# Setup phase of the graph network kernel: finer table stores, edge tables on the scalar engine, later relative targets, and rearranged scratch memory

A Trainium2 kernel in raw Bass, reviewed for correctness before it was run.

## The reference

~~~python
import numpy as np
import jax
import jax.numpy as jnp
def _softmax(x, axis=-1):
    return jax.nn.softmax(x, axis=axis)
def _gelu(x):
    return jax.nn.gelu(x, approximate=True)
def _silu(x):
    return jax.nn.silu(x)
def _sigmoid(x):
    return jax.nn.sigmoid(x)
def _layernorm(x, axis=-1, eps=1e-05):
    m = jnp.mean(x, axis=axis, keepdims=True)
    v = jnp.var(x, axis=axis, keepdims=True)
    return (x - m) / jnp.sqrt(v + eps)
def _scatter_add(tgt, idx, src, axis=0):
    return tgt.at[idx].add(src)
def _segment_sum(src, seg, n):
    return jax.ops.segment_sum(src, seg, n)
kernel_name = 'mk_gnn_resnorm_d2_gnn_r8_68098b'
def setup_inputs(seed: int=0):
    np.random.seed(seed)
    _w = jnp.asarray
    def _rec_inputs():
        import jax
        import jax.numpy as jnp
        _gk = jax.random.key(seed)
        x = -8.776e-05 + 1 * jax.random.normal(jax.random.fold_in(_gk, 1), (6250, 512), jnp.float32)
        src = jax.random.randint(jax.random.fold_in(_gk, 2), (100000,), 0, 6250, jnp.int32)
        dst = jnp.minimum((6250 * jax.random.uniform(jax.random.fold_in(_gk, 3), (100000,)) ** 2.0).astype(jnp.int32), 49999)
        _o = jnp.argsort(dst, stable=True)
        src = src[_o]
        dst = dst[_o]
        return (x, src, dst)
    x, src, dst = _rec_inputs()
    def _L0_gnn_setup():
        import jax, jax.numpy as jnp
        import numpy as np
        def _gcn_conv(x, edge_index, W, b):
            N = x.shape[0]
            loops = jnp.arange(N, dtype=edge_index.dtype)
            src = jnp.concatenate([edge_index[0], loops])
            dst = jnp.concatenate([edge_index[1], loops])
            deg = jax.ops.segment_sum(jnp.ones_like(dst, dtype=x.dtype), dst, num_segments=N)
            dinv = jnp.where(deg > 0, jax.lax.rsqrt(deg), 0.0)
            norm = dinv[src] * dinv[dst]
            xw = x @ W
            msgs = norm[:, None] * xw[src]
            out = jax.ops.segment_sum(msgs, dst, num_segments=N)
            return out + b
        key = jax.random.key(seed)
        ks = jax.random.split(key, 8)
        N, E = (1250, 20000)
        IN, OUT, TC = (512, 512, 256)
        x = jax.random.normal(ks[0], (N, IN), dtype=jnp.float32)
        t_emb = jax.random.normal(ks[1], (TC,), dtype=jnp.float32)
        edge_index = jax.random.randint(ks[2], (2, E), 0, N, dtype=jnp.int64)
        W = jax.random.normal(ks[3], (IN, OUT), dtype=jnp.float32) / np.sqrt(IN)
        b = jnp.zeros((OUT,), dtype=jnp.float32)
        Wt = jax.random.normal(ks[4], (TC, OUT), dtype=jnp.float32) / np.sqrt(TC)
        bt = jnp.zeros((OUT,), dtype=jnp.float32)
        return {'x': x, 't_emb': t_emb, 'edge_index': edge_index, 'W': W, 'b': b, 'Wt': Wt, 'bt': bt}
    _L0_gnn_all = _L0_gnn_setup()
    _L0_gnn_in = {k: v for k, v in _L0_gnn_all.items() if k in ('t_emb', 'W', 'b', 'Wt', 'bt')}
    del _L0_gnn_all
    def _L1_gnn_setup():
        import jax, jax.numpy as jnp
        import numpy as np
        N_NODES = 6250
        N_EDGES = 100000
        D_IN = 512
        D_OUT = 512
        def sage_conv(x, src, dst, Wl, Wr, b, num_nodes):
            msg = x[src]
            summed = jax.ops.segment_sum(msg, dst, num_segments=num_nodes)
            cnt = jax.ops.segment_sum(jnp.ones((src.shape[0],), dtype=x.dtype), dst, num_segments=num_nodes)
            mean = summed / jnp.maximum(cnt, 1.0)[:, None]
            return mean @ Wl.T + x @ Wr.T + b
        key = jax.random.key(seed)
        ks = jax.random.split(key, 8)
        s = 1.0 / np.sqrt(D_IN)
        x = jax.random.normal(ks[0], (N_NODES, D_IN), dtype=jnp.float32)
        edge_index = jax.random.randint(ks[1], (2, N_EDGES), 0, N_NODES, dtype=jnp.int64)
        Wl1 = jax.random.normal(ks[2], (D_OUT, D_IN), dtype=jnp.float32) * s
        Wr1 = jax.random.normal(ks[3], (D_OUT, D_IN), dtype=jnp.float32) * s
        b1 = jnp.zeros((D_OUT,), dtype=jnp.float32)
        Wl2 = jax.random.normal(ks[4], (D_IN, D_OUT), dtype=jnp.float32) * s
        Wr2 = jax.random.normal(ks[5], (D_IN, D_OUT), dtype=jnp.float32) * s
        b2 = jnp.zeros((D_IN,), dtype=jnp.float32)
        return {'x': x, 'edge_index': edge_index, 'Wl1': Wl1, 'Wr1': Wr1, 'b1': b1, 'Wl2': Wl2, 'Wr2': Wr2, 'b2': b2}
    _L1_gnn_all = _L1_gnn_setup()
    _L1_gnn_in = {k: v for k, v in _L1_gnn_all.items() if k in ('Wl1', 'Wr1', 'b1', 'Wl2', 'Wr2', 'b2')}
    del _L1_gnn_all
    return {'x': x, 'src': src, 'dst': dst, 'L0_gnn_t_emb': _L0_gnn_in['t_emb'], 'L0_gnn_W': _L0_gnn_in['W'], 'L0_gnn_b': _L0_gnn_in['b'], 'L0_gnn_Wt': _L0_gnn_in['Wt'], 'L0_gnn_bt': _L0_gnn_in['bt'], 'L1_gnn_Wl1': _L1_gnn_in['Wl1'], 'L1_gnn_Wr1': _L1_gnn_in['Wr1'], 'L1_gnn_b1': _L1_gnn_in['b1'], 'L1_gnn_Wl2': _L1_gnn_in['Wl2'], 'L1_gnn_Wr2': _L1_gnn_in['Wr2'], 'L1_gnn_b2': _L1_gnn_in['b2']}
def reference(x, src, dst, L0_gnn_t_emb, L0_gnn_W, L0_gnn_b, L0_gnn_Wt, L0_gnn_bt, L1_gnn_Wl1, L1_gnn_Wr1, L1_gnn_b1, L1_gnn_Wl2, L1_gnn_Wr2, L1_gnn_b2):
    import jax
    import jax.numpy as jnp
    def _L0_gnn_ref(x, t_emb, edge_index, W, b, Wt, bt):
        import jax, jax.numpy as jnp
        import numpy as np
        def _gcn_conv(x, edge_index, W, b):
            N = x.shape[0]
            loops = jnp.arange(N, dtype=edge_index.dtype)
            src = jnp.concatenate([edge_index[0], loops])
            dst = jnp.concatenate([edge_index[1], loops])
            deg = jax.ops.segment_sum(jnp.ones_like(dst, dtype=x.dtype), dst, num_segments=N)
            dinv = jnp.where(deg > 0, jax.lax.rsqrt(deg), 0.0)
            norm = dinv[src] * dinv[dst]
            xw = x @ W
            msgs = norm[:, None] * xw[src]
            out = jax.ops.segment_sum(msgs, dst, num_segments=N)
            return out + b
        h = _gcn_conv(x, edge_index, W, b)
        time_emb = t_emb @ Wt + bt
        return h + time_emb
    def _L1_gnn_ref(x, edge_index, Wl1, Wr1, b1, Wl2, Wr2, b2):
        import jax, jax.numpy as jnp
        import numpy as np
        N_NODES = 6250
        N_EDGES = 100000
        D_IN = 512
        D_OUT = 512
        def sage_conv(x, src, dst, Wl, Wr, b, num_nodes):
            msg = x[src]
            summed = jax.ops.segment_sum(msg, dst, num_segments=num_nodes)
            cnt = jax.ops.segment_sum(jnp.ones((src.shape[0],), dtype=x.dtype), dst, num_segments=num_nodes)
            mean = summed / jnp.maximum(cnt, 1.0)[:, None]
            return mean @ Wl.T + x @ Wr.T + b
        src, dst = (edge_index[0], edge_index[1])
        n = x.shape[0]
        h = sage_conv(x, src, dst, Wl1, Wr1, b1, n)
        h = jax.nn.relu(h)
        return sage_conv(h, src, dst, Wl2, Wr2, b2, n)
    edge_index = jnp.stack([src, dst])
    x = _layernorm(x + _L0_gnn_ref(x, L0_gnn_t_emb, edge_index, L0_gnn_W, L0_gnn_b, L0_gnn_Wt, L0_gnn_bt), axis=-1)
    x = _layernorm(x + _L1_gnn_ref(x, edge_index, L1_gnn_Wl1, L1_gnn_Wr1, L1_gnn_b1, L1_gnn_Wl2, L1_gnn_Wr2, L1_gnn_b2), axis=-1)
    return x
_drawn_inputs = setup_inputs
def setup_inputs(seed=0):
    import zlib
    import numpy as np
    out = dict(_drawn_inputs(seed))
    spreads = {'L0_gnn_b': (0.0, 0.1),
     'L0_gnn_bt': (0.0, 0.1),
     'L1_gnn_b1': (0.0, 0.1),
     'L1_gnn_b2': (0.0, 0.1)}
    factors = {}
    for name, (base, spread) in spreads.items():
        noise = np.random.default_rng([zlib.crc32(name.encode()), seed]).standard_normal(out[name].shape)
        drawn = base * np.exp(spread * noise) if base else spread * noise
        out[name] = jnp.asarray(drawn.astype(out[name].dtype))
    for name, factor in factors.items():
        out[name] = (out[name] * factor).astype(out[name].dtype)
    return out
~~~

## The kernel before

This version passed the check below.

Parts that the change does not touch are left out, as marked.

~~~python
import concourse.bass as bass
from concourse import mybir
from contextlib import ExitStack
def gnn_resnorm(nc, x, src, dst, t_emb, w0, b0, wt, bt, wl1t, wr1t, b1, wl2t, wr2t, b2, out):
    fp32, f32r, bf16 = mybir.dt.float32, mybir.dt.float32r, mybir.dt.bfloat16
    i32, i16 = mybir.dt.int32, mybir.dt.int16
    ALU, ACT = mybir.AluOpType, mybir.ActivationFunctionType
    N, D = x.shape
    E = src.shape[0]
    P = 128
    T = -(-N // P)
    TAIL = N - (T - 1) * P
    KD = D // P
    KE = t_emb.shape[0] // P
    EPS = 1e-5
    TILE_BITS = 63
    assert T + 1 <= TILE_BITS
    CH = 2
    GROUP = CH * P
    SLOTS = 10
    HR = 5
    REAL = -(-E // GROUP)
    NG = REAL + 1
    NBLK = REAL // SLOTS
    TAIL_GROUP = NBLK * SLOTS
    assert REAL == TAIL_GROUP + 1 and NBLK % 2 == 1
    PLANES = 3
    NC = NG * CH
    QC = 7
    CQ = NC // QC
    NW = TAIL_GROUP // HR
    SB = -(-NG // P)
    PR = 2
    SORT_GAP = 6500
    FIN_LAG = 3
    DEV_LAG = FIN_LAG + 1
    NORM_LAG = DEV_LAG + 1
    STORE_LAG = NORM_LAG + 1
    ENDS = T - FIN_LAG - 1
    assert STORE_LAG == FIN_LAG + 3 and ENDS == T - 4
    NL = 3
    EC = -(-E // P)
    TWOS = [(t, min(2, T // 7 - t % (T // 7))) for t in range(T) if t % (T // 7) % 2 == 0]
    HB = 34
    EPAD = NG * GROUP
    NB, BT = 7, T // 7
    assert EC % HB == 0 and NB * BT == T and EC // HB % 2 == 1
    assert CQ * QC == NC and CQ <= P and EPAD > P * EC
    ctx = ExitStack()
    with ctx:
        def sb(name, shape, dt, scope=ctx):
            return scope.enter_context(nc.sbuf_tensor(name, shape, dt))
        def pb(name, shape, dt):
            return ctx.enter_context(nc.psum_tensor(name, shape, dt))
        def sem(name):
            return ctx.enter_context(nc.semaphore(name))
        src_rows = nc.dram_tensor("src_rows", [NG, GROUP], i32, kind="Internal").ap()
        dst_rows = nc.dram_tensor("dst_rows", [NG, GROUP], i32, kind="Internal").ap()
        tables = [nc.dram_tensor(f"table{n}", [(T + (n == 0)) * P, PLANES * D], bf16, kind="Internal").ap() for n in range(NL)]
        rows32 = [nc.dram_tensor(f"rows32_{n}", [(T + 3) * P, D], fp32, kind="Internal").ap() for n in range(1, NL)]
        X = sb("X", [P, T, D], fp32)
        idx_tab = sb("idx_tab", [P, (NBLK + 1) * SLOTS * CH], fp32)
        dst_tab = sb("dst_tab", [P, NC], i16)
        dst_end = sb("dst_end", [P, CH], fp32)
        tile_base = sb("tile_base", [P, T + 1], fp32)
        ended = sb("ended", [1, 1 + NG], i32)
# ... lines 67 to 79 left out
        root = sb("root", [P, T], fp32)
        sqsum = sb("sqsum", [P, T], fp32)
        eps = sb("eps", [P, 1], fp32)
        unsorted = sb("unsorted", [1, 8], i32)
        idx_ring = sb("idx_ring", [P, 2 * SLOTS * CH], i32)
        early = ExitStack()
        dst_nat = sb("dst_nat", [P, EC], i32, early)
# ... lines 87 to 92 left out
        oh_hi = sb("oh_hi", [P, 2, T, HB], bf16, early)
        dst_next = sb("dst_next", [P, EC], i32, early)
        next_hi_i = sb("next_hi_i", [P, EC], i32, early)
        next_hi = sb("next_hi", [P, EC], bf16, early)
        falls = sb("falls", [P, EC], bf16, early)
        fall_sum = sb("fall_sum", [P, 1], fp32, early)
        hpad = sb("hpad", [1, EPAD - E], i32, early)
        early.close()
        mid = ExitStack()
        stage = sb("stage", [P, 2, BT, PLANES, D], bf16, mid)
        left_of = sb("left_of", [P, 2, 2, D], fp32, mid)
        cnt = sb("cnt", [P, T], fp32, mid)
        n_t = sb("n_t", [P, T], fp32, mid)
        end_t = sb("end_t", [P, T], fp32, mid)
        grp_f = sb("grp_f", [P, 2, T], fp32, mid)
        grp_i = sb("grp_i", [P, 2, T], i32, mid)
        grp_s = sb("grp_s", [P, 2, T], i32, mid)
        end_g = sb("end_g", [P, T], fp32, mid)
        iota_t = sb("iota_t", [P, T + 1], fp32, mid)
        iota_s = sb("iota_s", [P, SB], fp32, mid)
        pick = sb("pick", [P, SB + 1, T], fp32, mid)
        ended_s = sb("ended_s", [P, SB], fp32, mid)
        ended_w = sb("ended_w", [P, 1], fp32, mid)
        rooted_w = sb("rooted_w", [P, 2], fp32, mid)
        win_last = sb("win_last", [P, 1], fp32, mid)
        src_nat = sb("src_nat", [P, QC, P], i32, mid)
        drow_nat = sb("drow_nat", [P, QC, P], i32, mid)
        src_f = sb("src_f", [P, QC, P], fp32, mid)
        drow_f = sb("drow_f", [P, QC, P], fp32, mid)
        late_wt = sb("late_wt", [P, KE, D], fp32, mid)
        tcol = sb("tcol", [P, KE, 2], fp32, mid)
        bin_row = sb("bin_row", [P, D], fp32, mid)
        ended_h = sb("ended_h", [P, 1], fp32, mid)
        ended_f = sb("ended_f", [P, SB * P], fp32, mid)
        rel_f = sb("rel_f", [P, NC], fp32, mid)
        dst_f = sb("dst_f", [P, NC], fp32, mid)
        mid.close()
        oh = sb("oh", [P, SLOTS, CH, P], bf16)
        oh_next = sb("oh_next", [P, CH, P], bf16)
        W = sb("W", [P, 2, KD, D], fp32)
        selfbuf = sb("selfbuf", [P, PLANES * D // 2], fp32)
        planes = sb("planes", [P, PLANES * D], bf16)
        agg = sb("agg", [P, D], fp32)
        selfT = sb("selfT", [P, D], fp32)
        aggT = sb("aggT", [P, D], fp32)
# ... lines 138 to 171 left out
        S = {n: sem(n) for n in names}
# ... lines 173 to 216 left out
        def lagged(t1, lag):
            return nc.s_assert_within(t1 - lag, 1, T, skip_runtime_bounds_check_because="the first tiles are left out")
        def each(eng, first, end, part, most=T):
            with eng.If(end > first):
                with eng.Fori(first & TILE_BITS, end) as t:
# ... lines 222 to 233 left out
        def _(sp):
            load_columns(sp, dst_nat, 0)
            full = E // GROUP * GROUP
            for rows, edges in ((src_rows, src), (dst_rows, dst)):
# ... lines 238 to 242 left out
                sp.dma_start(flat[E:EPAD].rearrange("(a e) -> a e", a=1),
                             hpad[0:1, 0:EPAD - E]).then_inc(S["edges_copied"], 16)
            sp.wait_ge(S["consts_made"], 1)
            for rows, j in [(rows, j) for rows in rows32 for j in range(3)] + [(tables[0], 0)]:
                to = rows[(T + j) * P:(T + j + 1) * P, :]
# ... lines 248 to 269 left out
            for rows, buf in ((dst_rows, drow_nat), (src_rows, src_nat)):
                flat = rows.rearrange("g e -> (g e)")
                sp.dma_start(buf[0:CQ, :, :],
                             flat.rearrange("(q p e) -> p q e", p=CQ, e=P)).then_inc(S["rows_loaded"], 16)
            for buf, p0, row in ((bin_row, 0, b0), (bin_row, 1, bt)):
                sp.dma_start(buf[p0:p0 + 1, :], row.rearrange("(a d) -> a d", a=1)).then_inc(S["loads_done"], 16)
# ... lines 276 to 278 left out
                                 t_emb[k * P:(k + 1) * P].rearrange("(p a) -> p a", a=1)).then_inc(S["loads_done"], 16)
            sp.dma_start(late_wt[:, :, :], wt.rearrange("(k p) d -> p k d", p=P)).then_inc(S["loads_done"], 16)
            def load_weights(n, w, done):
                sp.dma_start(W[:, n, :, :], w.rearrange("(k p) d -> p k d", p=P)).then_inc(S[done], 16)
            def load_bias(row):
                sp.dma_start(b_all[:, :], row.rearrange("(a d) -> a d", a=1).to_broadcast([P, D])
                             ).then_inc(S["b_loaded"], 16)
            load_bias(b1)
            stored = (S["stage_stored0"], S["stage_stored1"])
            for b in range(NB):
                sp.wait_ge(S["staged"], (b + 1) * len(TWOS) // NB)
                sp.dma_start(tables[0][b * BT * P:(b + 1) * BT * P, :].rearrange("(t p) (a d) -> p t a d", p=P, a=PLANES),
                             stage[:, b % 2, :, :, :]).then_inc(stored[b % 2], 16)
            sp.wait_ge(S["tabs_made"], 2)
            sp.wait_ge(S["b0_made"], 1)
            sp.wait_ge(S["stage_stored0"], 16 * 4)
            sp.wait_ge(S["stage_stored1"], 16 * 3)
            for L in range(NL):
                if L == 0:
                    load_weights(0, w0, "wl_loaded")
                    load_weights(1, wr1t, "wr_loaded")
                elif L == 1:
                    sp.wait_ge(S["prod_ready"], T * L + FIN_LAG)
                    sp.wait_ge(S["planes_stored"], 16 * (T + STORE_LAG + 1))
                    load_weights(0, wl1t, "wl_loaded")
                else:
# ... lines 305 to 313 left out
        def _(pool):
# ... lines 315 to 329 left out
            nc.gpsimd.iota(iota_row[:, :], [[1, P]], base=0, channel_multiplier=0,
                           allow_small_or_imprecise_dtypes=True).then_inc(S["consts_made"], 1)
            pool.wait_ge(S["consts_made"], 1)
            nc.gpsimd.affine_select(out=ident[:, :], in_=ident[:, :], compare_op=ALU.not_equal, fill=1.0, base=0,
                                    pattern=[[-1, P]], channel_multiplier=1).then_inc(S["consts_made"], 1)
            pool.wait_ge(S["hist_done"], 1)
            nc.gpsimd.iota(iota_t[:, :], [[1, T + 1]], base=0, channel_multiplier=0,
                           allow_small_or_imprecise_dtypes=True)
            nc.gpsimd.iota(iota_s[:, :], [[P, SB]], base=0, channel_multiplier=1,
                           allow_small_or_imprecise_dtypes=True).then_inc(S["consts_made"], 1)
            pool.wait_ge(S["order_known"], 1)
            with pool.If(pool.value_load(unsorted[0:1, 0:1], min_val=0, max_val=EPAD) > 0):
                nc.gpsimd.affine_select(out=before[:, :], in_=ones[:, :], compare_op=ALU.is_gt, fill=0.0, base=0,
                                        pattern=[[1, P]], channel_multiplier=-1)
                nc.gpsimd.affine_select(out=not_before[:, :], in_=ones[:, :], compare_op=ALU.is_ge, fill=0.0, base=0,
                                        pattern=[[-1, P]], channel_multiplier=1).then_inc(S["sort_consts"], 1)
                last_edge = pool.to_reg(E - 1)
                with pool.Fori(0, EC) as c:
                    pool.wait_ge(S["sort_placed"], c + 1)
                    for k, rows in enumerate((src_rows, dst_rows)):
                        pool.sem_inc(S["sort_taken"], 1)
                        nc.gpsimd.indirect_dma_start(
                            out=rows.rearrange("g (e a) -> (g e) a", a=1),
                            out_offset=bass.IndirectOffsetOnAxis(ap=place_i[:, 0:1], axis=0),
                            in_=edge_val[:, k:k + 1], in_offset=None,
                            bounds_check=last_edge, oob_is_err=False).then_inc(S["sort_scattered"], 16)
                pool.wait_ge(S["sort_done"], 2)
            pool.nop()
            pool.wait_ge(S["zero_stored"], 16 * 7)
            for L in range(NL):
                if L == 0:
                    pool.wait_ge(S["stage_stored0"], 16 * 4)
                    pool.wait_ge(S["stage_stored1"], 16 * 3)
                else:
                    pool.wait_ge(S["planes_stored"], 16 * (T * L + STORE_LAG + 1))
                def gather(blk, half, groups):
                    pool.wait_ge(S["idx_copied"], blk + ((NBLK + 1) * L + 1))
                    for n in range(groups):
                        pool.wait_ge(slot_read[n], blk + (fills(n, L) + 1))
                        pool.sem_inc(S["slot_claimed"], 1)
                        for j in range(CH):
                            at = (half * SLOTS + n) * CH + j
                            nc.gpsimd.indirect_dma_start(
                                out=raw[:, n, j, :], out_offset=None, in_=tables[L][:, :],
                                in_offset=bass.IndirectOffsetOnAxis(ap=idx_ring[:, at:at + 1], axis=0),
                            ).then_inc(slot_full[n], 16)
                with pool.Fori(0, NBLK - 1, 2) as blk:
                    gather(blk, 0, SLOTS)
                    gather(blk + 1, 1, SLOTS)
                gather(NBLK - 1, 0, SLOTS)
                gather(NBLK, 1, 1)
        @block.vector
        def _(dve):
# ... lines 383 to 404 left out
            v.scalar_tensor_tensor(falls[:, :], next_hi[:, :], 0.0, falls[:, :], ALU.is_ge, ALU.mult,
                                   accum_out=fall_sum[:, :]).then_inc(S["order_read"], 1)
            dve.wait_ge(S["consts_made"], 1)
            dve.wait_ge(S["order_ps"], 1)
            v.tensor_copy(unsorted[0:1, 0:1], aggT_ps[0:1, 0:1]).then_inc(S["order_known"], 1)
# ... lines 410 to 413 left out
                v.tensor_tensor(oh_lo[:, half, :, :], iota_lo[:, :, :], lo_b, ALU.is_equal)
                v.tensor_tensor(oh_hi[:, half, :, :], iota_lo[:, 0:T, :], hi_b,
                                ALU.is_equal).then_inc(S["oh_ready"], 1)
            with dve.Fori(0, EC // HB - 1, 2) as b:
                one_hots(b, 0)
                one_hots(b + 1, 1)
            one_hots(EC // HB - 1, 0)
            dve.wait_ge(S["hist_done"], 1)
            dve.wait_ge(S["edges_copied"], 6 * 16)
            dve.wait_ge(S["consts_made"], 3)
            link(v.tensor_copy(cnt[:, :], hist_ps[:, 0:T]))
            link(v.tensor_scalar(rcnt[:, :], cnt[:, :], 1.0, None, ALU.max))
            v.tensor_scalar(dinv[:, :], cnt[:, :], 1.0, None, ALU.add).then_inc(S["deg_made"], 1)
            link(v.reciprocal(rcnt[:, :], rcnt[:, :]))
            dve.wait_ge(S["deg_made"], 2)
            v.reciprocal(dinv[:, :], dinv[:, :]).then_inc(S["deg_made"], 1)
            dve.wait_ge(S["total_ps"], 1)
            link(v.tensor_copy(n_t[:, :], tmp_ps[0][:, 0:T]))
            link(v.tensor_tensor_scan(end_t[:, :], ones[:, 0:T], n_t[:, :], 0.0, ALU.mult, ALU.add))
            v.tensor_tensor(grp_f[:, 0, :], end_t[:, :], n_t[:, :], ALU.subtract)
            link(v.tensor_scalar(grp_f[:, 1, :], end_t[:, :], -1.0, None, ALU.add))
            dve.wait_ge(S["order_known"], 1)
            with dve.If(dve.value_load(unsorted[0:1, 0:1], min_val=0, max_val=EPAD) > 0):
                dve.wait_ge(S["sort_loaded"], 32)
                dve.wait_ge(S["sort_consts"], 1)
                v.tensor_scalar(sort_tile_i[:, :], sort_dst[:, :], 7, None,
                                ALU.arith_shift_right).then_inc(S["sort_made"], 1)
                dve.wait_ge(S["sort_made"], 1)
                v.tensor_copy(sort_tile[:, :], sort_tile_i[:, :]).then_inc(S["sort_made"], 1)
                dve.wait_ge(S["sort_made"], 2)
                v.tensor_scalar(sort_skip[:, :], sort_tile[:, :], 0.0, float(2 * EPAD), ALU.is_lt,
                                ALU.mult).then_inc(S["sort_done"], 1)
                dve.wait_ge(S["sort_done"], 1)
# ... lines 447 to 468 left out
            link(v.tensor_scalar(grp_s[:, 1, :], grp_i[:, 1, :], 8, None, ALU.arith_shift_right))
            v.tensor_scalar(win_last[:, :], iota_s[:, 0:1], float(HR), float(HR - 1), ALU.mult, ALU.add)
            link(v.tensor_scalar(rooted_w[:, 1:2], iota_s[:, 0:1], 1.0, float(T + 1), ALU.add, ALU.min))
            link(v.tensor_scalar(end_g[:, :], grp_s[:, 1, :], 0.0, float(REAL - 1), ALU.max, ALU.min))
            v.tensor_copy(end_at[0:1, :], end_g[0:1, :])
            for q in range(SB):
                v.tensor_scalar(pick[:, q, :], end_g[:, :], iota_s[:, q:q + 1], 0.0, ALU.is_le,
                                ALU.add, accum_out=ended_s[:, q:q + 1])
            link(v.tensor_scalar(pick[:, SB, :], end_g[:, :], win_last[:, :], 0.0, ALU.is_le, ALU.add,
                                 accum_out=ended_w[:, :]))
            v.tensor_copy(ended_h[:, :], ended_w[:, :])
            link(v.tensor_scalar(rooted_w[:, 0:1], ended_w[:, :], 1.0, rooted_w[:, 1:2], ALU.add, ALU.max))
            v.tensor_scalar(rooted_w[:, 0:1], rooted_w[:, 0:1], float(T + 1), None,
                            ALU.min).then_inc(S["ended_made"], 1)
            dve.wait_ge(S["rows_loaded"], 32)
            v.tensor_copy(drow_f[0:CQ, :, :], drow_nat[0:CQ, :, :])
            v.tensor_scalar(src_f[0:CQ, :, :], src_nat[0:CQ, :, :], 0.0, float(N - 1), ALU.max,
                            ALU.min).then_inc(S["rows_cast"], 1)
            def biases():
                dve.wait_ge(S["bias_ps"], 1)
                dve.wait_ge(S["consts_made"], 2)
                v.tensor_copy(ident_b[:, :], ident[:, :])
                v.tensor_copy(bin_row[0:1, :], selfT_ps[0:1, :]).then_inc(S["b0_made"], 1)
                dve.wait_ge(S["ended_ps"], 1)
                v.tensor_copy(ended[0:1, 1:1 + NG], hist_ps[0:1, 0:NG])
                v.tensor_copy(rooted[0:1, 1:2 + NW], aggT_ps[0:1, 0:1 + NW])
                v.tensor_copy(halves[0:1, 1:2 + NW], aggT_ps[0:1, P:P + 1 + NW])
                v.tensor_copy(ended_f[0:1, :], hist_ps[0:1, 0:SB * P]).then_inc(S["ended_copied"], 1)
            def edge_tables():
                dve.wait_ge(S["src_ps"], 1)
                v.tensor_copy(idx_tab[:, 0:4 * CQ], tmp_ps[0][:, 0:4 * CQ])
                v.tensor_copy(idx_tab[:, 4 * CQ:NC], tmp_ps[1][:, 0:NC - 4 * CQ]).then_inc(S["tabs_made"], 1)
                dve.wait_ge(S["dst_ps"], 1)
                v.tensor_copy(dst_f[:, 0:4 * CQ], tmp_ps[2][:, 0:4 * CQ])
                v.tensor_copy(dst_f[:, 4 * CQ:NC], tmp_ps[3][:, 0:NC - 4 * CQ]).then_inc(S["tabs_made"], 1)
                dve.wait_ge(S["tabs_made"], 2)
                link(v.tensor_copy(iota_ps[:, 0:P], iota_row[:, :]))
            def relative_targets():
                dve.wait_ge(S["tabs_made"], 2)
                dve.wait_ge(S["base_ps"], 1)
                v.tensor_copy(dst_tab[:, :], dst_f[:, :])
                v.tensor_copy(rel_f[:, 0:CH], dst_f[:, 0:CH])
                link(v.scalar_tensor_tensor(
                    rel_f[:, CH:NC].rearrange("p (g j) -> p g j", j=CH),
                    hist_ps[:, 0:NG - 1].unsqueeze(2).to_broadcast([P, NG - 1, CH]), -float(P),
                    dst_f[:, CH:NC].rearrange("p (g j) -> p g j", j=CH), ALU.mult, ALU.add))
                v.tensor_scalar(dst_rel[:, 0:NC], rel_f[:, :], -1.0, float(P), ALU.max,
                                ALU.min).then_inc(S["rel_made"], 1)
                dve.wait_ge(S["rel_made"], 1)
            def low_planes(n):
                first, many = TWOS[n]
                dve.wait_ge(S["middle_made"], n + 1)
                b, k = first // BT, first % BT
                v.tensor_tensor(stage[:, b % 2, k:k + many, 2, :], left_of[:, n % 2, 0:many, :],
                                stage[:, b % 2, k:k + many, 1, :], ALU.subtract).then_inc(S["staged"], 1)
            for n, (first, many) in enumerate(TWOS):
                if n > 1:
                    dve.wait_ge(S["staged"], n - 1)
                for t in range(first, first + many):
                    dve.wait_ge(S["high_made"], t + 1)
                    made = v.scalar_tensor_tensor(left_of[:, n % 2, t - first, :], X[:, t, :], dinv[:, t:t + 1],
                                                  stage[:, t // BT % 2, t % BT, 0, :], ALU.mult, ALU.subtract)
                made.then_inc(S["left_made"], 1)
                if n > 0:
                    low_planes(n - 1)
                if n == 8:
                    biases()
                if n == 12:
                    edge_tables()
                if n == 16:
                    relative_targets()
            low_planes(len(TWOS) - 1)
            dve.wait_ge(S["tabs_made"], 2)
            dve.wait_ge(S["b0_all_ps"], 1)
            dve.wait_ge(S["stage_stored0"], 16 * 4)
            dve.wait_ge(S["stage_stored1"], 16 * 3)
            def own_rows(L, r):
                with dve.If(r > 1):
                    prev = nc.s_assert_within(r - 1, 1, T, skip_runtime_bounds_check_because="round 1 is left out")
                    dve.wait_ge(S["root_ready"], r + (T + 1) * (L - 1))
                    if L == 1:
                        v.tensor_tensor(tile_of_x(prev), root_ps[:, :], b_all[:, :],
                                        ALU.add).then_inc(S["root_added"], 1)
                    else:
                        v.tensor_tensor(tile_of_x(prev), b_all[:, :], tile_of_x(prev),
# ... lines 554 to 602 left out
            for L in range(NL):
# ... lines 604 to 607 left out
                def tile_end(t1):
                    g = dve.value_load(end_at[0:1, bass.ds(t1 - 1, 1)], min_val=0, max_val=REAL - 1)
                    dve.wait_ge(S["next_used"], t1 + T * L)
                    v.tensor_copy(dst_end[:, :], dst_tab[:, bass.ds(g * CH, CH)]).then_inc(S["end_copied"], 1)
                    dve.wait_ge(S["end_copied"], t1 + T * L)
                    for j in range(CH):
# ... lines 614 to 631 left out
                def half_block(which, cols, read, times):
                    dve.wait_ge(read, times)
                    v.tensor_tensor(
                        oh[:, which * HR:(which + 1) * HR, :, :].rearrange("p n j e -> p (n j) e"),
                        iota_ps[:, 0:P].unsqueeze(1).to_broadcast([P, HR * CH, P]),
                        dst_rel[:, cols].unsqueeze(2).to_broadcast([P, HR * CH, P]),
                        ALU.is_equal).then_inc(S["oh_made"], 1)
                def groups(b):
                    ends = halves_before(mybir.EngineType.DVE, b)
                    if L > 0:
                        rounds = rooted_before(mybir.EngineType.DVE, b)
                    for half in range(2):
                        if L > 0:
                            each(dve, rounds[half], rounds[half + 1], lambda r: own_rows(L, r), T + 1)
                        each(dve, ends[half], ends[half + 1], tile_end)
                        half_block(1 - half, bass.ds(b * (SLOTS * CH) + (half + 1) * HR * CH, HR * CH),
                                   slot_read[(SLOTS - 1, HR - 1)[half]], b + (fills(1, L) + half + 1))
                half_block(0, slice(0, HR * CH), slot_read[0], fills(0, L) + 1)
                with dve.Fori(0, NBLK) as b:
                    groups(b)
                ends = last_half(mybir.EngineType.DVE)
                each(dve, ends[0], ends[1], tile_end)
                if L == 1:
                    split(L, T - 4)
                    finish(L, T - 2)
                    take_high(L, T - 3)
                    finish(L, T - 1)
                    take_high(L, T - 2)
# ... lines 660 to 695 left out
        def _(act):
            a = nc.scalar
            act.sem_inc(S["h_stored"], 16 * (DEV_LAG + 1))
            act.sem_inc(S["planes_stored"], 16 * (STORE_LAG + 1))
            act.sem_inc(S["high_ready"], STORE_LAG)
            act.sem_inc(S["aggT_ready"], 1)
            act.sem_inc(S["agg_ready"], 1)
            act.sem_inc(S["h_ready"], DEV_LAG + 1)
            act.sem_inc(S["squares_made"], DEV_LAG)
            act.sem_inc(S["root_taken"], NORM_LAG)
            load_columns(act, dst_next, 1)
            act.wait_ge(S["consts_made"], 1)
            act.wait_ge(S["deg_made"], 1)
            a.activation(dinv[:, :], dinv[:, :], ACT.Sqrt).then_inc(S["deg_made"], 1)
            act.wait_ge(S["deg_made"], 3)
            act.wait_ge(S["x_loaded"], 16 * (1 + (T - 1) // 8))
            def middle_planes(n):
                first, many = TWOS[n]
                b, k = first // BT, first % BT
                act.wait_ge(S["left_made"], n + 1)
                a.activation(stage[:, b % 2, k:k + many, 1, :], left_of[:, n % 2, 0:many, :],
                             ACT.Copy).then_inc(S["middle_made"], 1)
            for n, (first, many) in enumerate(TWOS):
                b = first // BT
                if b >= 2 and first % BT == 0:
                    act.wait_ge((S["stage_stored0"], S["stage_stored1"])[b % 2], 16 * (b // 2))
                for t in range(first, first + many):
                    a.activation(stage[:, b % 2, t % BT, 0, :], X[:, t, :], ACT.Copy,
                                 scale=dinv[:, t:t + 1]).then_inc(S["high_made"], 1)
                if n > 0:
                    middle_planes(n - 1)
            middle_planes(len(TWOS) - 1)
            act.wait_ge(S["tabs_made"], 1)
            def next_indices(to_half, of_block):
                a.activation(idx_ring[:, bass.ds(to_half * (SLOTS * CH), SLOTS * CH)],
                             idx_tab[:, bass.ds(of_block * (SLOTS * CH), SLOTS * CH)],
                             ACT.Copy).then_inc(S["idx_copied"], 1)
            for blk in range(2):
                next_indices(blk, blk)
            act.wait_ge(S["tabs_made"], 2)
            act.wait_ge(S["b0_made"], 1)
            act.wait_ge(S["stage_stored0"], 16 * 4)
            act.wait_ge(S["stage_stored1"], 16 * 3)
            def take_transposed(L, t1):
                act.wait_ge(S["aggT_done"], t1 + T * L)
                a.activation(aggT[:, :], aggT_ps[:, :], ACT.Copy).then_inc(S["aggT_ready"], 1)
            def tile_end(L, t1):
                scale = (dinv, rcnt, rcnt)[L]
                if L < 2:
                    lag = (STORE_LAG, DEV_LAG + 1)[L]
                    with act.If(t1 > lag):
                        store_planes(L, lagged(t1, lag))
# ... lines 748 to 751 left out
                act.wait_ge(S["sum_ready"], t1 + T * L)
                a.activation(agg[:, :], sums_of(L, t1), ACT.Copy,
                             scale=scale[:, bass.ds(t1 - 1, 1)]).then_inc(S["agg_ready"], 1)
                if L == 0:
                    act.dma_start(own_planes, tables[0][bass.ds(t1 * P, P), :]).then_inc(S["self_loaded"], 16)
                if L == 1:
                    with act.If(t1 > DEV_LAG):
# ... lines 759 to 772 left out
            def own_rows(L, r):
                act.wait_ge(S["selfT_done"], r + ((T + 2) * (L - 1) + 1))
                a.activation(selfT[:, :], selfT_ps[:, :], ACT.Copy).then_inc(S["selfT_ready"], 1)
                act.dma_start(selfbuf[:, 0:D], rows32[L - 1][bass.ds(r * P + P, P), :]).then_inc(S["self_loaded"], 16)
            def deviation(L, t1):
                act.wait_ge(S["mean_ready"], t1 + (L // 2 * T + DEV_LAG))
                junk = selfT if L == 0 else hbuf
                a.activation(junk[:, :], tile_of_x(t1), ACT.Square, bias=column(sums, t1),
                             accum_out=column(sqsum, t1)).then_inc(S["squares_made"], 1)
                act.wait_ge(S["squares_made"], t1 + (L // 2 * T + DEV_LAG))
                a.activation(column(root, t1), column(sqsum, t1), ACT.Sqrt, scale=1.0 / D,
                             bias=eps[:, 0:1]).then_inc(S["root_taken"], 1)
            def high_plane(L, t1):
                tile = t1 + (T * L + STORE_LAG)
# ... lines 787 to 790 left out
                if L == 0:
                    act.wait_ge(S["norm_ready"], t1 + STORE_LAG)
                    a.activation(plane(L, t1, 0), tile_of_x(t1), ACT.Copy).then_inc(S["high_ready"], 1)
                    act.dma_start(rows32[0][bass.ds(t1 * P - P, P), :], tile_of_x(t1)).then_inc(S["x_stored"], 16)
                    return
# ... lines 796 to 806 left out
            def middle_plane(L, t1):
                act.wait_ge(S["split_step"], (t1 + T * L + STORE_LAG) * 2)
                a.activation(plane(L, t1, 1), remainder(L, t1), ACT.Copy).then_inc(S["mid_ready"], 1)
            def store_planes(L, t1):
                act.wait_ge(S["planes_ready"], t1 + (T * L + STORE_LAG + 1))
                act.dma_start(tables[L + 1][bass.ds(t1 * P - P, P), :],
                              plane(L, t1, 0, PLANES)).then_inc(S["planes_stored"], 16)
                if L == 1 and not drained(L, t1):
                    reload(t1)
# ... lines 816 to 821 left out
            for L in range(NL):
# ... lines 823 to 828 left out
                if L == 0:
                    act.dma_start(own_planes, tables[0][0:P, :]).then_inc(S["self_loaded"], 16)
                else:
                    act.dma_start(selfbuf[:, 0:D], rows32[L - 1][0:P, :]).then_inc(S["self_loaded"], 16)
                    act.wait_ge(S["selfT_done"], (T + 2) * (L - 1) + 1)
                    a.activation(selfT[:, :], selfT_ps[:, :], ACT.Copy).then_inc(S["selfT_ready"], 1)
                    act.dma_start(selfbuf[:, 0:D], rows32[L - 1][P:2 * P, :]).then_inc(S["self_loaded"], 16)
                def groups(b):
# ... lines 837 to 839 left out
                    for half in range(2):
                        if L > 0:
                            each(act, rounds[half], rounds[half + 1], lambda r: own_rows(L, r), T + 1)
                        each(act, ends[half], ends[half + 1], lambda t1: tile_end(L, t1))
                    act.wait_ge(slot_read[SLOTS - 1], b + (fills(1, L) + 2))
                    next_indices(b % 2, (b + 2) % (NBLK + 1))
                with act.Fori(0, NBLK) as b:
# ... lines 847 to 904 left out
        def _(pe):
# ... lines 906 to 915 left out
            pe.sem_inc(S["prod_ready"], FIN_LAG)
            pe.wait_ge(S["consts_made"], 2)
            pe.wait_ge(S["order_read"], 1)
            mm(aggT_ps[0:1, 0:1], fall_sum[:, :], ones[:, 0:1], start=True, stop=True).then_inc(S["order_ps"], 1)
# ... lines 920 to 932 left out
            pe.wait_ge(S["deg_made"], 1)
            mm(tmp_ps[0][:, 0:T], ones[:, :], cnt[:, :], start=True, stop=True).then_inc(S["total_ps"], 1)
            pe.wait_ge(S["order_known"], 1)
            with pe.If(pe.value_load(unsorted[0:1, 0:1], min_val=0, max_val=EPAD) > 0):
# ... lines 937 to 949 left out
            pe.wait_ge(S["b0_made"], 1)
            mm(selfT_ps[:, :], ones[0:1, :], bin_row[0:1, :], start=True, stop=True).then_inc(S["b0_all_ps"], 1)
            pe.wait_ge(S["ended_made"], 1)
            for q in range(SB):
# ... lines 954 to 956 left out
            pe.wait_ge(S["ended_copied"], 1)
            mm(hist_ps[:, 0:SB * P], ones[0:1, :], ended_f[0:1, :], start=True, stop=True).then_inc(S["base_ps"], 1)
            pe.wait_ge(S["rows_cast"], 1)
            for rows, banks, done in ((src_f, tmp_ps[0:2], "src_ps"), (drow_f, tmp_ps[2:4], "dst_ps")):
# ... lines 961 to 963 left out
                last.then_inc(S[done], 1)
            pe.wait_ge(S["tabs_made"], 2)
            def tile_end(L, n, t1):
                tile = t1 + T * L
# ... lines 968 to 1018 left out
            for L in range(NL):
# ... lines 1020 to 1025 left out
                def groups(b):
# ... lines 1027 to 1029 left out
                    for n in range(SLOTS):
                        if L > 0 and n % HR == 0:
                            each(pe, rounds[n // HR], rounds[n // HR + 1], lambda r: own_rows(L, r), T + 1)
                        group(b, n, ends[n], ends[n + 1])
                def group(b, n, first, end):
                    if n % HR == 0:
                        pe.wait_ge(S["oh_made"], b * (SLOTS // HR) + ((NW + 1) * L + n // HR + 1))
                    pe.wait_ge(slot_full[n], b * (16 * CH) + 16 * CH * (fills(n, L) + 1))
                    with pe.If(end > first):
                        add_rows(sums_of(L, first + 1), oh[:, n, :, :], n, False)
# ... lines 1040 to 1044 left out
                    with pe.Else():
                        add_rows(sums_of(L, first + 1), oh[:, n, :, :], n, False).then_inc(slot_read[n], 1)
                    pe.nop()
                with pe.Fori(0, NBLK) as b:
# ... lines 1049 to 1055 left out
_INS = ['x', 'src', 'dst', 'L0_gnn_t_emb', 'L0_gnn_W', 'L0_gnn_b', 'L0_gnn_Wt', 'L0_gnn_bt', 'L1_gnn_Wl1', 'L1_gnn_Wr1',
        'L1_gnn_b1', 'L1_gnn_Wl2', 'L1_gnn_Wr2', 'L1_gnn_b2']
_TRANSPOSED = ('L1_gnn_Wl1', 'L1_gnn_Wr1', 'L1_gnn_Wl2', 'L1_gnn_Wr2')
def build(nc, arrays):
    args = [nc.dram_tensor(f"in_{n}", arrays[f"in_{n}"].shape, mybir.dt.from_np(arrays[f"in_{n}"].dtype),
                           kind="ExternalInput").ap() for n in _INS]
    out = nc.dram_tensor("out_0", arrays["in_x"].shape, mybir.dt.float32, kind="ExternalOutput").ap()
# ... lines 1063 to 1075 left out
~~~

## The change

The change shortens the setup before the first gather loop. Each pair of feature tiles is stored to `tables[0]` as soon as it is staged, the PSUM copies of the edge tables move from the vector to the scalar engine, and an early `Sqrt` warms the activation table. The relative targets are computed in place in `dst_f` after the last low plane. `dst_f` and `ended_f` now sit under `oh` and `oh_next`, so weight loads and gathers need not wait for them, and the vector engine builds its first one-hots before the table stores finish.

~~~diff
--- before.py
+++ after.py
@@ -40,8 +40,10 @@
     assert STORE_LAG == FIN_LAG + 3 and ENDS == T - 4
     NL = 3
     EC = -(-E // P)
     TWOS = [(t, min(2, T // 7 - t % (T // 7))) for t in range(T) if t % (T // 7) % 2 == 0]
+    PAIRS = len(TWOS) // 7
+    assert len(TWOS) == 7 * PAIRS
     HB = 34
     EPAD = NG * GROUP
     NB, BT = 7, T // 7
     assert EC % HB == 0 and NB * BT == T and EC // HB % 2 == 1
@@ -98,8 +100,11 @@
         fall_sum = sb("fall_sum", [P, 1], fp32, early)
         hpad = sb("hpad", [1, EPAD - E], i32, early)
         early.close()
         mid = ExitStack()
+        dst_f = sb("dst_f", [P, NC], fp32, mid)
+        ended_f = sb("ended_f", [P, SB * P], fp32, mid)
+        assert 4 * (NC + SB * P) <= 2 * SLOTS * CH * P + 2 * CH * P
         stage = sb("stage", [P, 2, BT, PLANES, D], bf16, mid)
         left_of = sb("left_of", [P, 2, 2, D], fp32, mid)
         cnt = sb("cnt", [P, T], fp32, mid)
         n_t = sb("n_t", [P, T], fp32, mid)
@@ -122,11 +127,8 @@
         late_wt = sb("late_wt", [P, KE, D], fp32, mid)
         tcol = sb("tcol", [P, KE, 2], fp32, mid)
         bin_row = sb("bin_row", [P, D], fp32, mid)
         ended_h = sb("ended_h", [P, 1], fp32, mid)
-        ended_f = sb("ended_f", [P, SB * P], fp32, mid)
-        rel_f = sb("rel_f", [P, NC], fp32, mid)
-        dst_f = sb("dst_f", [P, NC], fp32, mid)
         mid.close()
         oh = sb("oh", [P, SLOTS, CH, P], bf16)
         oh_next = sb("oh_next", [P, CH, P], bf16)
         W = sb("W", [P, 2, KD, D], fp32)
@@ -284,16 +286,17 @@
                 sp.dma_start(b_all[:, :], row.rearrange("(a d) -> a d", a=1).to_broadcast([P, D])
                              ).then_inc(S["b_loaded"], 16)
             load_bias(b1)
             stored = (S["stage_stored0"], S["stage_stored1"])
-            for b in range(NB):
-                sp.wait_ge(S["staged"], (b + 1) * len(TWOS) // NB)
-                sp.dma_start(tables[0][b * BT * P:(b + 1) * BT * P, :].rearrange("(t p) (a d) -> p t a d", p=P, a=PLANES),
-                             stage[:, b % 2, :, :, :]).then_inc(stored[b % 2], 16)
+            for n, (first, many) in enumerate(TWOS):
+                b, k = first // BT, first % BT
+                sp.wait_ge(S["staged"], n + 1)
+                sp.dma_start(tables[0][first * P:(first + many) * P, :].rearrange("(t p) (a d) -> p t a d", p=P, a=PLANES),
+                             stage[:, b % 2, k:k + many, :, :]).then_inc(stored[b % 2], 16)
             sp.wait_ge(S["tabs_made"], 2)
             sp.wait_ge(S["b0_made"], 1)
-            sp.wait_ge(S["stage_stored0"], 16 * 4)
-            sp.wait_ge(S["stage_stored1"], 16 * 3)
+            sp.wait_ge(S["stage_stored0"], 16 * 4 * PAIRS)
+            sp.wait_ge(S["stage_stored1"], 16 * 3 * PAIRS)
             for L in range(NL):
                 if L == 0:
                     load_weights(0, w0, "wl_loaded")
                     load_weights(1, wr1t, "wr_loaded")
@@ -357,10 +360,10 @@
             pool.nop()
             pool.wait_ge(S["zero_stored"], 16 * 7)
             for L in range(NL):
                 if L == 0:
-                    pool.wait_ge(S["stage_stored0"], 16 * 4)
-                    pool.wait_ge(S["stage_stored1"], 16 * 3)
+                    pool.wait_ge(S["stage_stored0"], 16 * 4 * PAIRS)
+                    pool.wait_ge(S["stage_stored1"], 16 * 3 * PAIRS)
                 else:
                     pool.wait_ge(S["planes_stored"], 16 * (T * L + STORE_LAG + 1))
                 def gather(blk, half, groups):
                     pool.wait_ge(S["idx_copied"], blk + ((NBLK + 1) * L + 1))
@@ -419,9 +422,8 @@
                 one_hots(b + 1, 1)
             one_hots(EC // HB - 1, 0)
             dve.wait_ge(S["hist_done"], 1)
             dve.wait_ge(S["edges_copied"], 6 * 16)
-            dve.wait_ge(S["consts_made"], 3)
             link(v.tensor_copy(cnt[:, :], hist_ps[:, 0:T]))
             link(v.tensor_scalar(rcnt[:, :], cnt[:, :], 1.0, None, ALU.max))
             v.tensor_scalar(dinv[:, :], cnt[:, :], 1.0, None, ALU.add).then_inc(S["deg_made"], 1)
             link(v.reciprocal(rcnt[:, :], rcnt[:, :]))
@@ -431,8 +433,9 @@
             link(v.tensor_copy(n_t[:, :], tmp_ps[0][:, 0:T]))
             link(v.tensor_tensor_scan(end_t[:, :], ones[:, 0:T], n_t[:, :], 0.0, ALU.mult, ALU.add))
             v.tensor_tensor(grp_f[:, 0, :], end_t[:, :], n_t[:, :], ALU.subtract)
             link(v.tensor_scalar(grp_f[:, 1, :], end_t[:, :], -1.0, None, ALU.add))
+            dve.wait_ge(S["consts_made"], 3)
             dve.wait_ge(S["order_known"], 1)
             with dve.If(dve.value_load(unsorted[0:1, 0:1], min_val=0, max_val=EPAD) > 0):
                 dve.wait_ge(S["sort_loaded"], 32)
                 dve.wait_ge(S["sort_consts"], 1)
@@ -488,32 +491,26 @@
                 dve.wait_ge(S["bias_ps"], 1)
                 dve.wait_ge(S["consts_made"], 2)
                 v.tensor_copy(ident_b[:, :], ident[:, :])
                 v.tensor_copy(bin_row[0:1, :], selfT_ps[0:1, :]).then_inc(S["b0_made"], 1)
+            def tile_end_counts():
                 dve.wait_ge(S["ended_ps"], 1)
                 v.tensor_copy(ended[0:1, 1:1 + NG], hist_ps[0:1, 0:NG])
                 v.tensor_copy(rooted[0:1, 1:2 + NW], aggT_ps[0:1, 0:1 + NW])
                 v.tensor_copy(halves[0:1, 1:2 + NW], aggT_ps[0:1, P:P + 1 + NW])
                 v.tensor_copy(ended_f[0:1, :], hist_ps[0:1, 0:SB * P]).then_inc(S["ended_copied"], 1)
-            def edge_tables():
-                dve.wait_ge(S["src_ps"], 1)
-                v.tensor_copy(idx_tab[:, 0:4 * CQ], tmp_ps[0][:, 0:4 * CQ])
-                v.tensor_copy(idx_tab[:, 4 * CQ:NC], tmp_ps[1][:, 0:NC - 4 * CQ]).then_inc(S["tabs_made"], 1)
-                dve.wait_ge(S["dst_ps"], 1)
-                v.tensor_copy(dst_f[:, 0:4 * CQ], tmp_ps[2][:, 0:4 * CQ])
-                v.tensor_copy(dst_f[:, 4 * CQ:NC], tmp_ps[3][:, 0:NC - 4 * CQ]).then_inc(S["tabs_made"], 1)
+            def column_numbers():
                 dve.wait_ge(S["tabs_made"], 2)
                 link(v.tensor_copy(iota_ps[:, 0:P], iota_row[:, :]))
             def relative_targets():
                 dve.wait_ge(S["tabs_made"], 2)
                 dve.wait_ge(S["base_ps"], 1)
                 v.tensor_copy(dst_tab[:, :], dst_f[:, :])
-                v.tensor_copy(rel_f[:, 0:CH], dst_f[:, 0:CH])
                 link(v.scalar_tensor_tensor(
-                    rel_f[:, CH:NC].rearrange("p (g j) -> p g j", j=CH),
+                    dst_f[:, CH:NC].rearrange("p (g j) -> p g j", j=CH),
                     hist_ps[:, 0:NG - 1].unsqueeze(2).to_broadcast([P, NG - 1, CH]), -float(P),
                     dst_f[:, CH:NC].rearrange("p (g j) -> p g j", j=CH), ALU.mult, ALU.add))
-                v.tensor_scalar(dst_rel[:, 0:NC], rel_f[:, :], -1.0, float(P), ALU.max,
+                v.tensor_scalar(dst_rel[:, 0:NC], dst_f[:, :], -1.0, float(P), ALU.max,
                                 ALU.min).then_inc(S["rel_made"], 1)
                 dve.wait_ge(S["rel_made"], 1)
             def low_planes(n):
                 first, many = TWOS[n]
@@ -532,17 +529,15 @@
                 if n > 0:
                     low_planes(n - 1)
                 if n == 8:
                     biases()
-                if n == 12:
-                    edge_tables()
-                if n == 16:
-                    relative_targets()
+                if n == 11:
+                    tile_end_counts()
+                if n == 18:
+                    column_numbers()
             low_planes(len(TWOS) - 1)
+            relative_targets()
             dve.wait_ge(S["tabs_made"], 2)
-            dve.wait_ge(S["b0_all_ps"], 1)
-            dve.wait_ge(S["stage_stored0"], 16 * 4)
-            dve.wait_ge(S["stage_stored1"], 16 * 3)
             def own_rows(L, r):
                 with dve.If(r > 1):
                     prev = nc.s_assert_within(r - 1, 1, T, skip_runtime_bounds_check_because="round 1 is left out")
                     dve.wait_ge(S["root_ready"], r + (T + 1) * (L - 1))
@@ -646,8 +641,12 @@
                         each(dve, ends[half], ends[half + 1], tile_end)
                         half_block(1 - half, bass.ds(b * (SLOTS * CH) + (half + 1) * HR * CH, HR * CH),
                                    slot_read[(SLOTS - 1, HR - 1)[half]], b + (fills(1, L) + half + 1))
                 half_block(0, slice(0, HR * CH), slot_read[0], fills(0, L) + 1)
+                if L == 0:
+                    dve.wait_ge(S["b0_all_ps"], 1)
+                    dve.wait_ge(S["stage_stored0"], 16 * 4 * PAIRS)
+                    dve.wait_ge(S["stage_stored1"], 16 * 3 * PAIRS)
                 with dve.Fori(0, NBLK) as b:
                     groups(b)
                 ends = last_half(mybir.EngineType.DVE)
                 each(dve, ends[0], ends[1], tile_end)
@@ -704,8 +703,9 @@
             act.sem_inc(S["squares_made"], DEV_LAG)
             act.sem_inc(S["root_taken"], NORM_LAG)
             load_columns(act, dst_next, 1)
             act.wait_ge(S["consts_made"], 1)
+            a.activation(sqsum[:, 0:1], eps[:, 0:1], ACT.Sqrt)
             act.wait_ge(S["deg_made"], 1)
             a.activation(dinv[:, :], dinv[:, :], ACT.Sqrt).then_inc(S["deg_made"], 1)
             act.wait_ge(S["deg_made"], 3)
             act.wait_ge(S["x_loaded"], 16 * (1 + (T - 1) // 8))
@@ -714,17 +714,26 @@
                 b, k = first // BT, first % BT
                 act.wait_ge(S["left_made"], n + 1)
                 a.activation(stage[:, b % 2, k:k + many, 1, :], left_of[:, n % 2, 0:many, :],
                              ACT.Copy).then_inc(S["middle_made"], 1)
+            def edge_tables():
+                act.wait_ge(S["src_ps"], 1)
+                a.activation(idx_tab[:, 0:4 * CQ], tmp_ps[0][:, 0:4 * CQ], ACT.Copy)
+                a.activation(idx_tab[:, 4 * CQ:NC], tmp_ps[1][:, 0:NC - 4 * CQ], ACT.Copy).then_inc(S["tabs_made"], 1)
+                act.wait_ge(S["dst_ps"], 1)
+                a.activation(dst_f[:, 0:4 * CQ], tmp_ps[2][:, 0:4 * CQ], ACT.Copy)
+                a.activation(dst_f[:, 4 * CQ:NC], tmp_ps[3][:, 0:NC - 4 * CQ], ACT.Copy).then_inc(S["tabs_made"], 1)
             for n, (first, many) in enumerate(TWOS):
                 b = first // BT
                 if b >= 2 and first % BT == 0:
-                    act.wait_ge((S["stage_stored0"], S["stage_stored1"])[b % 2], 16 * (b // 2))
+                    act.wait_ge((S["stage_stored0"], S["stage_stored1"])[b % 2], 16 * PAIRS * (b // 2))
                 for t in range(first, first + many):
                     a.activation(stage[:, b % 2, t % BT, 0, :], X[:, t, :], ACT.Copy,
                                  scale=dinv[:, t:t + 1]).then_inc(S["high_made"], 1)
                 if n > 0:
                     middle_planes(n - 1)
+                if n == 15:
+                    edge_tables()
             middle_planes(len(TWOS) - 1)
             act.wait_ge(S["tabs_made"], 1)
             def next_indices(to_half, of_block):
                 a.activation(idx_ring[:, bass.ds(to_half * (SLOTS * CH), SLOTS * CH)],
@@ -733,10 +742,10 @@
             for blk in range(2):
                 next_indices(blk, blk)
             act.wait_ge(S["tabs_made"], 2)
             act.wait_ge(S["b0_made"], 1)
-            act.wait_ge(S["stage_stored0"], 16 * 4)
-            act.wait_ge(S["stage_stored1"], 16 * 3)
+            act.wait_ge(S["stage_stored0"], 16 * 4 * PAIRS)
+            act.wait_ge(S["stage_stored1"], 16 * 3 * PAIRS)
             def take_transposed(L, t1):
                 act.wait_ge(S["aggT_done"], t1 + T * L)
                 a.activation(aggT[:, :], aggT_ps[:, :], ACT.Copy).then_inc(S["aggT_ready"], 1)
             def tile_end(L, t1):
~~~

## The check

The check is the build for the chip, then a run in the instruction-level simulator with its race detector on. The run must end, and the outputs must be finite and agree with the reference within bounds. The ways it can end:

A. it passes
B. a data race: two accesses to the same memory (SBUF, PSUM or DRAM) that nothing orders, a PSUM bank conflict among them
C. a semaphore race: a wait that different increments can meet, or an increment or clear that is not ordered with a wait and can change what the wait sees
D. deadlock or hang: instructions wait on each other for ever, whether the build finds the cycle, the simulator stops, or the run times out
E. NaN or inf turns up in an output or on the way
F. wrong values: finite, but they differ from the reference by more than the check allows
G. a read of memory that was never written or still holds another tile's data, or an access out of bounds
H. the build refuses the kernel: no space, an operand or instruction that the hardware rules do not allow, or a check of the builder such as low-precision accumulation
I. the chip stops the program with an error

## The review, before the run

Sizes: T = 49, NC = 784, CQ = 112, SB = 4, and `TWOS` has 28 entries, four per batch, so PAIRS = 4.

**Store counts.** Batches 0, 2, 4, 6 give 16 DMAs on `stage_stored0`, or 256. Batches 1, 3, 5 give 12, or 192. Final waits are `16 * 4 * PAIRS` = 256 and `16 * 3 * PAIRS` = 192 on SP, Pool, DVE and ACT. The reuse wait `16 * PAIRS * (b // 2)` asks 64, 64, 128, 128, 192 for b = 2..6. Stores of batch b cannot be issued before ACT passes its own wait for b, so only complete earlier batches can meet each threshold. Several DMAs share a semaphore, but every wait is for the full sum. Source and destination shapes agree, also for `many` = 1.

**Deadlock.** PE produces `src_ps` only after `ended_copied`, which DVE gives at n = 11. ACT blocks on it at n = 15, having already fed DVE through n = 14. At ACT n = 16, `stage_stored0` ≥ 128 needs staged 12, which DVE reaches at n = 12 without the edge tables. DVE's `column_numbers` at n = 18 needs `tabs_made` 2, which ACT gave at n = 15. No cycle.

**Changed producer of `tabs_made`.** It used to imply that DVE had finished the `ended`, `rooted` and `halves` copies. ACT now makes it, but `middle_planes(27)` waits for `left_made` 28, later than n = 11 in DVE order. PE waits for `ended_copied` itself. By n = 15 ACT has seen `left_made` 15, so PE also inherits DVE's earlier PSUM reads.

**Overlays.** `dst_f` takes bytes 0–3136 and `ended_f` 3136–5184. `oh` takes 0–5120 and `oh_next` 5120–5632. The first `half_block` writes bytes 0–2560, which overlap only `dst_f`, after `dve.wait_ge(S["rel_made"], 1)`. Later `oh` and `oh_next` writes follow `base_ps` and the moved stage waits. `W` starts at 5632, over `stage` alone, and SP waits for all stores. Gathers do not reach `dst_f` or `ended_f`. Other mid tensors move up by 5184 bytes. By estimate `hpad` falls under `left_of`, first written after `edges_copied`, and Pool's `iota_t` and `iota_s` lie beyond the early buffers.

**Moved waits.** `consts_made` 3 still precedes the visible reads of `iota_s`. `ones` in the scan is covered by the earlier wait for 1. `b0_all_ps` is waited before the first `groups(b)`.

**Warm-up.** `a.activation(sqsum[:, 0:1], eps[:, 0:1], ACT.Sqrt)` follows `consts_made` 1. The memset of `eps` is not shown, but `eps` likely explains that existing wait. The column is rewritten later on ACT, after waits that include its own increments.

**Numerics.** `ACT.Copy` of integers below 2^24 from PSUM in fp32 is exact. In-place `dst_f` gives the same numbers as `rel_f`: columns 0 and 1 stay absolute and the rest subtract 128 times the base.

**Least trusted place.** In `relative_targets`, `v.tensor_copy(dst_tab[:, :], dst_f[:, :])` reads `dst_f`, and the next DVE instruction overwrites it with no wait. This is a same-engine write after read. The Trainium skill's VectorE page measures staleness for read-after-write only; an in-order engine streams the earlier read first. Elsewhere the code guards such reuse, as in `dve.wait_ge(S["staged"], n - 1)` before `left_of`, so a detector that demands completion would report it.

A second doubt is `hist_ps`, now read after the last staged increment. If it shared a bank with an accumulator that PE opens before its first `oh_made` wait, no wait would order the two. Its placement is not shown. A dedicated bank, or one first used at a tile end, is safe.

Chances: A 0.57, B 0.31, C 0.03, D 0.03, E 0.01, F 0.02, G 0.02, H 0.01, I 0.00.

Forecast: A.

## The result

The version failed with a data race.

~~~text
RaceCondition: Single-core race (core 0)
WRITE(dst_f) without proper synchronization with prior op READ(dst_f) which is DVE instruction #165, but this WRITE is only synchronized with DVE instructions through #162.
Prior Instruction I-1403 : DVE TensorCopy wait:S[base_ps]>=1 out=[dt.int16@dst_tab_set:[[784, 128], [1, 784]]] in=[dt.float32@dst_f_set:[[784, 128], [1, 784]]] 
Current Instruction I-1404 : DVE TensorScalarPtr out=[dt.float32@dst_f_set+2:[[784, 128], [1, 782]]] in=[dt.float32@root_ps_set:[[512, 128], [1, 391], [0, 2]], -128, dt.float32@dst_f_set+2:[[784, 128], [1, 782]]] op0=AluOpType.mult reverse0=False op1=AluOpType.add reverse1=False apply_transpose=False is_tensor_scalar_addr=False is_scalar_tensor_tensor=True is_tensor_tensor_scan=False negate_second_output=False  update:S[chain]++1
~~~

## The repair

A later version passed the same check. Against the failing version:

~~~diff
--- before.py
+++ after.py
@@ -498,19 +498,19 @@
                 v.tensor_copy(rooted[0:1, 1:2 + NW], aggT_ps[0:1, 0:1 + NW])
                 v.tensor_copy(halves[0:1, 1:2 + NW], aggT_ps[0:1, P:P + 1 + NW])
                 v.tensor_copy(ended_f[0:1, :], hist_ps[0:1, 0:SB * P]).then_inc(S["ended_copied"], 1)
             def column_numbers():
                 dve.wait_ge(S["tabs_made"], 2)
                 link(v.tensor_copy(iota_ps[:, 0:P], iota_row[:, :]))
             def relative_targets():
                 dve.wait_ge(S["tabs_made"], 2)
                 dve.wait_ge(S["base_ps"], 1)
-                v.tensor_copy(dst_tab[:, :], dst_f[:, :])
+                link(v.tensor_copy(dst_tab[:, :], dst_f[:, :]))
                 link(v.scalar_tensor_tensor(
                     dst_f[:, CH:NC].rearrange("p (g j) -> p g j", j=CH),
                     hist_ps[:, 0:NG - 1].unsqueeze(2).to_broadcast([P, NG - 1, CH]), -float(P),
                     dst_f[:, CH:NC].rearrange("p (g j) -> p g j", j=CH), ALU.mult, ALU.add))
                 v.tensor_scalar(dst_rel[:, 0:NC], dst_f[:, :], -1.0, float(P), ALU.max,
                                 ALU.min).then_inc(S["rel_made"], 1)
                 dve.wait_ge(S["rel_made"], 1)
             def low_planes(n):
                 first, many = TWOS[n]
~~~

## Why

The fault is in `relative_targets`. The change removed `rel_f` and made the subtraction work in place, which left these two vector instructions next to each other:

`v.tensor_copy(dst_tab[:, :], dst_f[:, :])`

`link(v.scalar_tensor_tensor(dst_f[:, CH:NC]...`

The first reads all 784 columns of `dst_f`. The second overwrites columns 2 to 783, which the tool prints as `dst_f_set+2:[[784, 128], [1, 782]]`. The hazard is a write after a read, with both instructions on the vector engine.

Nothing between the two waits for the first to finish. It carries no increment: the tool prints I-1403 with `wait:S[base_ps]>=1` and no update. I-1404 is printed with no wait. The wait on `base_ps` stands before the copy, so it can prove only things that happened earlier. The detector therefore reports that the read is DVE instruction #165 while the write is "only synchronized with DVE instructions through #162". Here program order on the vector engine is not accepted as ordering.

Before the change the same sequence was clean. `dst_f` was read by two copies and by the `scalar_tensor_tensor`, and the result went to `rel_f`. No instruction there wrote `dst_f`, and the two writes into `rel_f` covered disjoint columns (0 to 1, and 2 to 783). Removing the second buffer turned a read followed by a read into a read followed by a write.

The repair has one working line, `link(v.tensor_copy(dst_tab[:, :], dst_f[:, :]))`. The `update:S[chain]++1` on I-1404, which was already linked, shows that `link` attaches an increment of `chain`. The definition is left out, but its use between dependent vector instructions elsewhere implies a wait on that count as well. With it, the write starts only once the copy has completed. That is a real ordering, so the line cures the race and does not merely silence the check.

The repair leaves everything else in the change as it was: store counts, the move of the edge tables to the scalar engine, overlays, moved waits and the early `Sqrt`. Since that version passed, none of them fails this check.

The tool does not name the event that covers instructions through #162. The printed code fits one reading: `low_planes(27)` waits for `middle_made` 28, which follows `left_made` 28, and after the instruction that carries that increment the vector engine issues the last two low-plane subtractions (#163 and #164) and then the copy (#165).

## On a chip

Possibly only the checker objects. The Trainium skill's VectorE page measures stale data on one engine for a read after a write, and draws the next operation as held until after the last input is consumed, but it also says that an operation that is not held starts earlier, and it gives no measurement of a write after a read. No chip run is shown, so harm is neither shown nor excluded.

## The review in hindsight

The review named the exact pair of instructions as its least trusted place, said that a detector demanding completion would report it, and gave B 0.31, yet forecast A.

The step that went wrong is "an in-order engine streams the earlier read first". That argues about the chip, while the check is a race detector. It supports a forecast of A only if the detector accepts program order on one engine for a write after a read.

The code already spoke against that. `dve.wait_ge(S["staged"], n - 1)` stands before the `left_of` slot is written again. The scalar engine's read of that slot is already covered by the `middle_made` wait inside `low_planes`, so the remaining purpose of the `staged` wait is the vector engine's own earlier read. The review quoted this line but drew only a conditional conclusion from it, about a detector that demands completion. The earlier version also kept `rel_f` apart, so this place offered no example of such an unguarded overwrite passing.

The second doubt, about `hist_ps`, was not the failure. The tool prints that operand as `root_ps_set`, so it does not have a bank of its own, but the repaired version passes without touching it.

## What to carry to other kernels

When a scratch buffer is removed and an operation is made in place, list every earlier reader of the surviving buffer, on the same engine too, and find the semaphore or explicit drain that shows each one finished before the new write. This detector does not count program order on the vector engine as ordering for a write after a read. A wait that stands before the reader cannot cover it; where both are compute instructions, before the overwrite there must be a wait on an increment made by the reader, or by something that shows the reader has finished, or, where both are on one engine, an explicit drain.
